# A change to a kernel

A Trainium2 kernel in Tile for eight cores. Each change is traced through the code before it is run; then its result is given, and at the end why.

## The inputs

From the reference program:

~~~python
kernel_name = 'mk_adaln_ffn_d1_seqx_r4_ec64cc'
~~~

The reference program's inputs, by name, type and shape, before any split over the cores:

~~~text
x: bfloat16 [64, 64, 1024]
cond_128: bfloat16 [64, 128]
fside_S_0: bfloat16 [64]
L0_cond_weight: bfloat16 [64, 16, 9]
L0_cond_c_weight: bfloat16 [64, 128]
L0_ffn_gate_w: bfloat16 [1025, 3]
L0_ffn_gate_b: bfloat16 [3]
L0_ffn_w1: bfloat16 [3, 1024, 1024]
L0_ffn_b1: bfloat16 [3, 1024]
L0_ffn_w2: bfloat16 [3, 1024, 1024]
L0_ffn_b2: bfloat16 [3, 1024]
~~~

## The kernel

This version passes the check below.

~~~python
import numpy as np
from concourse import mybir, bass
BF = mybir.dt.bfloat16
F32 = mybir.dt.float32
ALU = mybir.AluOpType
ACT = mybir.ActivationFunctionType
AX = mybir.AxisListType
def input_shard_spec():
    ax = ("core_a", "core_b", "hbm")
    return {"x": (ax, None, None), "cond_128": (ax, None)}
def kernel(tc, ins, outs):
    nc = tc.nc
    x, cond, cbias = ins["x"], ins["cond_128"], ins["fside_S_0"]
    cw, ccw = ins["L0_cond_weight"], ins["L0_cond_c_weight"]
    gw, gb = ins["L0_ffn_gate_w"], ins["L0_ffn_gate_b"]
    w1, b1, w2, b2 = ins["L0_ffn_w1"], ins["L0_ffn_b1"], ins["L0_ffn_w2"], ins["L0_ffn_b2"]
    out = outs[0]
    ident_d = nc.inline_tensor(np.eye(128, dtype=np.float32), name="ident_c")
    with tc.sbuf_pool(name="cst", bufs=1) as cst, tc.sbuf_pool(name="wk", bufs=2) as wk:
        wd = cst.tile([64, 2, 144], BF, name="wd")
        nc.gpsimd.memset(wd[:], 0.0)
        xp = cst.tile([128, 4, 1040], BF, name="xp")
        nc.gpsimd.memset(xp[:, :, 0:4], 0.0)
        nc.gpsimd.memset(xp[:, :, 1028:1040], 0.0)
        ident = cst.tile([128, 128], BF, name="ident")
        identf = cst.tile([128, 128], F32, name="identf")
        nc.sync.dma_start(out=identf[:], in_=ident_d[:])
        nc.vector.tensor_copy(ident[:], identf[:])
        for g in range(4):
            nc.scalar.dma_start(out=wd[16 * g:16 * g + 16, g % 2, :], in_=cw[16 * g:16 * g + 16].rearrange("o i k -> o (i k)"))
        ccn = cst.tile([64, 128], BF, name="ccn")
        nc.scalar.dma_start(out=ccn[:], in_=ccw[:, :])
        cn = cst.tile([8, 128], BF, name="cn")
        nc.scalar.dma_start(out=cn[:], in_=cond[:, :])
        biasb = cst.tile([128, 64], BF, name="biasb")
        nc.scalar.dma_start(out=biasb[:], in_=cbias[:].unsqueeze(0).to_broadcast([128, 64]))
        for p in range(4):
            nc.sync.dma_start(out=xp[:, p, 4:1028], in_=x[2 * p:2 * p + 2].rearrange("n c l -> (n c) l"))
        gwm = cst.tile([128, 8, 3], BF, name="gwm")
        nc.scalar.dma_start(out=gwm[:], in_=gw[0:1024, :].rearrange("(m s) e -> m s e", s=8))
        gwl = cst.tile([128, 3], BF, name="gwl")
        nc.scalar.dma_start(out=gwl[:], in_=gw[1024:1025, :].to_broadcast([128, 3]))
        gbb = cst.tile([128, 3], BF, name="gbb")
        nc.scalar.dma_start(out=gbb[:], in_=gb[:].unsqueeze(0).to_broadcast([128, 3]))
        b1b = cst.tile([128, 3, 1024], BF, name="b1b")
        nc.scalar.dma_start(out=b1b[:], in_=b1[:, :].unsqueeze(0).to_broadcast([128, 3, 1024]))
        W1 = [[None] * 2 for _ in range(3)]
        for hf in range(2):
            for e in range(3):
                W1[e][hf] = cst.tile([128, 8, 512], BF, name=f"w1_{e}_{hf}")
                nc.sync.dma_start(out=W1[e][hf][:], in_=w1[e, :, 512 * hf:512 * hf + 512].rearrange("(m s) f -> m s f", s=8))
        b2b = cst.tile([128, 3, 1024], BF, name="b2b")
        nc.scalar.dma_start(out=b2b[:], in_=b2[:, :].unsqueeze(0).to_broadcast([128, 3, 1024]))
        W2 = []
        for e in range(3):
            t = cst.tile([128, 8, 1024], BF, name=f"w2_{e}")
            nc.sync.dma_start(out=t[:], in_=w2[e].rearrange("(j p) d -> p j d", p=128))
            W2.append(t)
        ones = cst.tile([128, 1], F32, name="ones")
        nc.vector.memset(ones[:], 1.0)
        hT = cst.tile([128, 8, 8, 64], BF, name="hT")
        h0lo = cst.tile([128, 8, 8], BF, name="h0lo")
        A = cst.tile([128, 8, 2], F32, name="A")
        ctxb = cst.tile([128, 8, 64], F32, name="ctxb")
        wr = cst.tile([128, 9, 64], BF, name="wr")
        K = cst.tile([128, 4, 3], F32, name="K")
        xb = cst.tile([128, 4, 1024], F32, name="xb")
        with tc.psum_pool(name="pa", bufs=1) as pa:
            wd4 = cst.tile([64, 9, 4, 32], BF, name="wd4")
            wdv = wd[:].rearrange("o c (i k) -> o k (c i)", k=9)
            for r in range(4):
                nc.vector.tensor_copy(wd4[:, :, r, :], wdv)
            for lo, n in ((0, 5), (5, 4)):
                pw = pa.tile([128, 512], F32, name="pw")
                for k in range(lo, lo + n):
                    q = 8 - k
                    nc.tensor.matmul(pw[:, (k - lo) * 64:(k - lo) * 64 + 64], wd4[:, q].rearrange("o r c -> o (r c)"), ident[0:64, 0:64], start=True, stop=True)
                nc.scalar.copy(wr[:, lo:lo + n, :], pw[:, 0:n * 64].rearrange("p (k c) -> p k c", c=64))
            pt = pa.tile([128, 72], F32, name="pt")
            nc.tensor.matmul(pt[:, 0:64], ccn[:], ident[0:64, 0:64], start=True, stop=True)
            nc.tensor.matmul(pt[:, 64:72], cn[:], ident[0:8, 0:8], start=True, stop=True)
            cwT = cst.tile([128, 64], BF, name="cwT")
            nc.vector.tensor_copy(cwT[:], pt[:, 0:64])
            cTb = cst.tile([128, 8, 128], BF, name="cTb")
            nc.vector.tensor_copy(cTb[:], pt[:, 64:72].unsqueeze(2).to_broadcast([128, 8, 128]))
            pc = pa.tile([128, 8, 64], F32, name="pc")
            for n in range(8):
                nc.tensor.matmul(pc[:, n, :], cTb[:, n, :], cwT[:], start=True, stop=True)
            nc.vector.tensor_tensor(out=ctxb[:], in0=pc[:], in1=biasb[:].unsqueeze(1).to_broadcast([128, 8, 64]), op=ALU.add)
            for p in range(4):
                ps = pa.tile([128, 4, 512], F32, name="ps")
                for u in range(16):
                    s0, s1 = max(0, u - 8), min(7, u)
                    for r in range(4):
                        nc.tensor.matmul(
                            ps[:, r, s0 * 32:(s1 + 1) * 32],
                            xp[32 * r:32 * r + 32, p, u:u + 1017:8],
                            wr[32 * r:32 * r + 32, 8 - u + s0:8 - u + s1 + 1, 32 * (r % 2):32 * (r % 2) + 32],
                            start=(u == 0), stop=(u == 15), skip_group_check=True)
                for n2 in range(2):
                    n = 2 * p + n2
                    hv = hT[:, :, n, :].rearrange("p s (h c) -> p h s c", h=2)
                    pv = ps[:, 2 * n2:2 * n2 + 2, 0:256].rearrange("p h (s c) -> p h s c", c=32)
                    for h in range(2):
                        nc.vector.tensor_tensor(
                            out=hv[:, h], in0=pv[:, h],
                            in1=ctxb[:, n, 32 * h:32 * h + 32].unsqueeze(1).to_broadcast([128, 8, 32]), op=ALU.add)
                    nc.vector.scalar_tensor_tensor(
                        out=h0lo[:, n, :], in0=pv[:, 0, :, 0], scalar=ctxb[:, n, 0:1], in1=hT[:, :, n, 0],
                        op0=ALU.add, op1=ALU.subtract)
                    junk = wk.tile([128, 8, 64], BF, name="junk")
                    nc.scalar.activation(junk[:, :, 0:19], hT[:, :, n, 0:19], ACT.Abs, accum_out=A[:, n, 0:1])
                    nc.scalar.activation(junk[:, :, 19:64], hT[:, :, n, 19:64], ACT.Abs, accum_out=A[:, n, 1:2])
        with tc.psum_pool(name="pb", bufs=1) as pb:
            g0 = pb.tile([8, 3], F32, name="g0")
            for s in range(8):
                nc.tensor.matmul(g0[:], hT[:, s, :, 0], gwm[:, s, :], start=(s == 0), stop=False)
            for s in range(8):
                nc.tensor.matmul(g0[:], h0lo[:, :, s], gwm[:, s, :], start=False, stop=(s == 7))
            gs = pb.tile([8, 2], F32, name="gs")
            for j in range(2):
                nc.tensor.matmul(gs[:, j:j + 1], A[:, :, j], ones[:], start=True, stop=True)
            info = cst.tile([8, 8], F32, name="info")
            L = cst.tile([8, 3], F32, name="L")
            d = cst.tile([8, 8], F32, name="d")
            V = nc.vector
            V.tensor_scalar(out=d[:, 0:1], in0=gs[:, 0:1], scalar1=1.0 / (19 * 1024), scalar2=1e-8, op0=ALU.mult, op1=ALU.add)
            V.reciprocal(d[:, 1:2], d[:, 0:1])
            V.scalar_tensor_tensor(out=info[:, 0:1], in0=gs[:, 1:2], scalar=1.0 / (45 * 1024), in1=d[:, 1:2], op0=ALU.mult, op1=ALU.mult)
            V.tensor_tensor(out=L[:], in0=g0[:], in1=gbb[0:8, :], op=ALU.add)
            V.scalar_tensor_tensor(out=L[:], in0=gwl[0:8, :], scalar=info[:, 0:1], in1=L[:], op0=ALU.mult, op1=ALU.add)
            q = cst.tile([8, 2, 3], F32, name="q")
            V.tensor_scalar(out=q[:, 0, 0:1], in0=L[:, 0:1], scalar1=L[:, 1:2], scalar2=None, op0=ALU.is_ge)
            V.tensor_scalar(out=q[:, 0, 1:3], in0=L[:, 0:2], scalar1=L[:, 2:3], scalar2=None, op0=ALU.is_ge)
            V.tensor_scalar(out=q[:, 1, :], in0=q[:, 0, :], scalar1=-1.0, scalar2=1.0, op0=ALU.mult, op1=ALU.add)
            X = cst.tile([8, 3], F32, name="X")
            V.tensor_tensor(out=info[:, 1:2], in0=q[:, 0, 0:1], in1=q[:, 0, 1:2], op=ALU.mult)
            V.tensor_tensor(out=info[:, 3:4], in0=q[:, 1, 1:2], in1=q[:, 1, 2:3], op=ALU.mult)
            V.tensor_tensor(out=X[:, 0:1], in0=q[:, 1, 0:1], in1=q[:, 1, 1:2], op=ALU.mult)
            V.tensor_tensor(out=X[:, 2:3], in0=q[:, 0, 1:2], in1=q[:, 0, 2:3], op=ALU.mult)
            V.tensor_scalar(out=info[:, 2:3], in0=info[:, 1:2], scalar1=info[:, 3:4], scalar2=-1.0, op0=ALU.add, op1=ALU.mult)
            V.tensor_scalar(out=info[:, 2:3], in0=info[:, 2:3], scalar1=1.0, scalar2=None, op0=ALU.add)
            V.tensor_scalar(out=X[:, 1:2], in0=X[:, 0:1], scalar1=X[:, 2:3], scalar2=-1.0, op0=ALU.add, op1=ALU.mult)
            V.tensor_scalar(out=X[:, 1:2], in0=X[:, 1:2], scalar1=1.0, scalar2=None, op0=ALU.add)
            V.tensor_tensor(out=info[:, 4:7], in0=info[:, 1:4], in1=X[:], op=ALU.add)
            V.tensor_scalar(out=info[:, 4:7], in0=info[:, 4:7], scalar1=-1.0, scalar2=1.0, op0=ALU.mult, op1=ALU.add)
            oh = cst.tile([8, 8, 64], F32, name="oh")
            V.tensor_copy(oh[:], identf[0:8, 0:8].unsqueeze(2).to_broadcast([8, 8, 64]))
            pi = pb.tile([128, 4, 8], F32, name="pi")
            LT = pb.tile([128, 4, 3], F32, name="LT")
            for p in range(4):
                nc.tensor.matmul(pi[:, p, 0:7], oh[:, 2 * p:2 * p + 2, :].rearrange("b i c -> b (i c)"), info[:, 0:7], start=True, stop=True)
                for s in range(8):
                    nc.tensor.matmul(LT[:, p, :], hT[:, s, 2 * p:2 * p + 2, :].rearrange("m n c -> m (n c)"), gwm[:, s, :], start=(s == 0), stop=(s == 7))
            ti = cst.tile([128, 4, 8], F32, name="ti")
            V.tensor_copy(ti[:, :, 0:7], pi[:, :, 0:7])
            lg = cst.tile([128, 4, 3], F32, name="lg")
            V.tensor_tensor(out=lg[:], in0=LT[:], in1=gbb[:].unsqueeze(1).to_broadcast([128, 4, 3]), op=ALU.add)
            t3 = cst.tile([128, 4, 3], F32, name="t3")
            bc3 = lambda a: a.to_broadcast([128, 4, 3])
            V.tensor_tensor(out=t3[:], in0=gwl[:].unsqueeze(1).to_broadcast([128, 4, 3]), in1=bc3(ti[:, :, 0:1]), op=ALU.mult)
            V.tensor_tensor(out=lg[:], in0=lg[:], in1=t3[:], op=ALU.add)
            mx = cst.tile([128, 4, 1], F32, name="mx")
            V.tensor_reduce(out=mx[:], in_=lg[:], op=ALU.max, axis=AX.X)
            V.tensor_tensor(out=lg[:], in0=lg[:], in1=bc3(mx[:]), op=ALU.subtract)
            E = cst.tile([128, 4, 3], F32, name="E")
            nc.scalar.activation(E[:], lg[:], ACT.Exp)
            sc = cst.tile([128, 4, 8], F32, name="sc")
            c = lambda i: sc[:, :, i:i + 1]
            e = lambda i: E[:, :, i:i + 1]
            V.tensor_tensor(out=c(0), in0=e(0), in1=e(1), op=ALU.min)
            V.tensor_tensor(out=c(1), in0=e(0), in1=e(1), op=ALU.max)
            V.tensor_tensor(out=c(2), in0=c(1), in1=e(2), op=ALU.min)
            V.tensor_tensor(out=c(4), in0=c(1), in1=e(2), op=ALU.max)
            V.tensor_tensor(out=c(5), in0=c(0), in1=c(2), op=ALU.max)
            V.tensor_reduce(out=c(3), in_=E[:], op=ALU.add, axis=AX.X)
            V.reciprocal(c(3), c(3))
            V.tensor_tensor(out=sc[:, :, 4:6], in0=sc[:, :, 4:6], in1=c(3).to_broadcast([128, 4, 2]), op=ALU.mult)
            V.tensor_tensor(out=c(6), in0=c(4), in1=c(5), op=ALU.add)
            V.tensor_scalar(out=c(6), in0=c(6), scalar1=1e-8, scalar2=None, op0=ALU.add)
            V.reciprocal(c(6), c(6))
            V.tensor_tensor(out=sc[:, :, 4:6], in0=sc[:, :, 4:6], in1=c(6).to_broadcast([128, 4, 2]), op=ALU.mult)
            V.tensor_tensor(out=K[:], in0=ti[:, :, 1:4], in1=bc3(c(4)), op=ALU.mult)
            V.tensor_tensor(out=t3[:], in0=ti[:, :, 4:7], in1=bc3(c(5)), op=ALU.mult)
            V.tensor_tensor(out=K[:], in0=K[:], in1=t3[:], op=ALU.add)
            for p in range(4):
                for ex in range(3):
                    V.scalar_tensor_tensor(out=xb[:, p], in0=b2b[:, ex], scalar=K[:, p, ex:ex + 1], in1=xp[:, p, 4:1028] if ex == 0 else xb[:, p], op0=ALU.mult, op1=ALU.add)
        actT = [cst.tile([128, 8, 128], BF, name=f"actT{i}", tag="actT", bufs=6) for i in range(12)] if False else {}
        with tc.psum_pool(name="pz", bufs=2) as pz:
            for p in range(4):
                for ex in range(3):
                    at = wk.tile([128, 8, 128], BF, name="at", bufs=6)
                    actT[p, ex] = at
                    for hf in range(2):
                        z = pz.tile([128, 512], F32, name="z")
                        for s in range(8):
                            nc.tensor.matmul(z[:], hT[:, s, 2 * p:2 * p + 2, :].rearrange("m n c -> m (n c)"), W1[ex][hf][:, s, :], start=(s == 0), stop=(s == 7))
                        zb = wk.tile([128, 512], F32, name="zb")
                        nc.vector.tensor_tensor(out=zb[:], in0=z[:], in1=b1b[:, ex, 512 * hf:512 * hf + 512], op=ALU.add)
                        a = wk.tile([128, 512], BF, name="a")
                        t = wk.tile([128, 512], F32, name="t")
                        k = K[:, p, ex:ex + 1]
                        if ex == 0:
                            nc.scalar.activation(t[:], zb[:], ACT.Tanh)
                        elif ex == 1:
                            nc.scalar.activation(t[:], zb[:], ACT.Gelu)
                        else:
                            nc.scalar.activation(t[:], zb[:], ACT.Tanh, scale=0.5)
                            nc.vector.tensor_scalar(out=t[:], in0=t[:], scalar1=0.5, scalar2=0.5, op0=ALU.mult, op1=ALU.add)
                            nc.vector.tensor_tensor(out=t[:], in0=t[:], in1=zb[:], op=ALU.mult)
                        nc.vector.tensor_scalar(out=a[:], in0=t[:], scalar1=k, scalar2=None, op0=ALU.mult)
                        tp = pz.tile([128, 4, 128], BF, name="tp")
                        for j in range(4):
                            nc.tensor.transpose(tp[:, j, :], a[:, 128 * j:128 * j + 128], ident[:])
                        nc.vector.tensor_copy(at[:, 4 * hf:4 * hf + 4, :], tp[:])
                ob = wk.tile([128, 1024], BF, name="ob")
                for dh in range(2):
                    o = pz.tile([128, 512], F32, name="o")
                    for ex in range(3):
                        for j in range(8):
                            nc.tensor.matmul(o[:], actT[p, ex][:, j, :], W2[ex][:, j, 512 * dh:512 * dh + 512], start=(ex == 0 and j == 0), stop=(ex == 2 and j == 7))
                    nc.vector.tensor_tensor(out=ob[:, 512 * dh:512 * dh + 512], in0=o[:], in1=xb[:, p, 512 * dh:512 * dh + 512], op=ALU.add)
                every = wk.tile([128, 8, 1024], BF, name="every", bufs=1)
                with tc.collective(replica_groups=[list(range(8))], shared_outs=[every[:]], sems=1) as cc:
                    (recv,) = cc.sems
                    inc = cc.remote_dma_broadcast_einops(every[:], ob[:], remote_sem=recv, repeat="R p f -> S p R f")
                    cc.wait_inc(recv, inc, acquire=[every[:]])
                for r in range(8):
                    nc.sync.dma_start(out=out[8 * r + 2 * p:8 * r + 2 * p + 2].rearrange("n c l -> (n c) l"), in_=every[:, r, :])
~~~

## The check

Each version is built for the chip and then run in the instruction-level simulator with its race detector on. The run must end, and the outputs must be finite and agree with the reference within bounds. A version can fail by a data race, a semaphore race, a deadlock, NaN or inf, wrong values, a read of memory that it has not written, or a refusal by the build. The simulator fills memory that was never written with NaN and refuses most reads of bytes that still belong to an earlier tile. Tile gives a tile its slot at its first write; tiles of one tag take their slots in the order in which the code first writes them, while other ready work may be reordered; a deadlock over slots is found when the kernel is built.

## Change 1, to the kernel above

~~~diff
--- before.py
+++ after.py
@@ -1,5 +1,10 @@
 import numpy as np
 from concourse import mybir, bass
+from concourse.libnrt import TRN2_NUM_CORES_PER_NODE as NODE, PhysicalAddress, get_dma_mask_from_physical, logical_to_physical_core_id
+from concourse.kernels.custom_comms.operand import DstId, remote_transfer
+from concourse.kernels.custom_comms.mesh import tile_mesh_allgather_device
+I32 = mybir.dt.int32
+ET = mybir.EngineType
 BF = mybir.dt.bfloat16
 F32 = mybir.dt.float32
 ALU = mybir.AluOpType
@@ -8,6 +13,24 @@
 def input_shard_spec():
     ax = ("core_a", "core_b", "hbm")
     return {"x": (ax, None, None), "cond_128": (ax, None)}
+def consts():
+    c = np.zeros((128, 192), np.float32)
+    c[:, 0:128] = np.eye(128)
+    c[:, 128:136] = np.arange(8)
+    c[:8, 136:144] = np.triu(np.ones((8, 8)), 1)
+    c[:, 144:152] = 1
+    c[:, 152:161] = [0, 0, 0, 2, 2, 2, 1, 1, 1]
+    c[:8, 161] = np.arange(8)
+    c[:, 162] = np.arange(128) % 64
+    c[:, 163:166] = np.arange(3)
+    c[:, 166:178] = [1, 3, 5, 7] * 3
+    c[:, 178:184] = [0, 0, 0, 6, 0, 0]
+    c[:, 184:192] = np.arange(8) * 512
+    return c
+def cores(arm):
+    lg = arm.logical % NODE
+    ph = lambda q: logical_to_physical_core_id(q, arm.node_id_4, trn_type="TRN2")
+    return lg % 8, ph(lg), lambda r: ph(lg - lg % 8 + r)
 def kernel(tc, ins, outs):
     nc = tc.nc
     x, cond, cbias = ins["x"], ins["cond_128"], ins["fside_S_0"]
@@ -15,17 +38,24 @@
     gw, gb = ins["L0_ffn_gate_w"], ins["L0_ffn_gate_b"]
     w1, b1, w2, b2 = ins["L0_ffn_w1"], ins["L0_ffn_b1"], ins["L0_ffn_w2"], ins["L0_ffn_b2"]
     out = outs[0]
-    ident_d = nc.inline_tensor(np.eye(128, dtype=np.float32), name="ident_c")
+    const_d = nc.inline_tensor(consts(), name="const_c")
+    V = nc.vector
+    OK = "the indices are computed in range"
+    def load_regs(ap, eng, hi):
+        return nc.values_load_multi_w_load_instructions(ap, engines=[eng], min_val=0, max_val=hi, skip_runtime_bounds_check_because=OK)[1]
     with tc.sbuf_pool(name="cst", bufs=1) as cst, tc.sbuf_pool(name="wk", bufs=2) as wk:
+        w1p_cm = tc.sbuf_pool(name="w1p", bufs=1)
+        w1p = w1p_cm.__enter__()
         wd = cst.tile([64, 2, 144], BF, name="wd")
-        nc.gpsimd.memset(wd[:], 0.0)
-        xp = cst.tile([128, 4, 1040], BF, name="xp")
-        nc.gpsimd.memset(xp[:, :, 0:4], 0.0)
-        nc.gpsimd.memset(xp[:, :, 1028:1040], 0.0)
+        V.memset(wd[:], 0.0)
+        xp = cst.tile([128, 4, 1040], BF, name="xp", tag="xp")
+        V.memset(xp[:, :, 0:4], 0.0)
+        V.memset(xp[:, :, 1028:1040], 0.0)
+        ck = cst.tile([128, 192], F32, name="ck")
+        nc.sync.dma_start(out=ck[:], in_=const_d[:])
         ident = cst.tile([128, 128], BF, name="ident")
-        identf = cst.tile([128, 128], F32, name="identf")
-        nc.sync.dma_start(out=identf[:], in_=ident_d[:])
-        nc.vector.tensor_copy(ident[:], identf[:])
+        V.tensor_copy(ident[:], ck[:, 0:128])
+        iota, tri, one8, kc = ck[0:8, 128:136], ck[0:8, 136:144], ck[0:8, 144:152], ck[0:8, 152:161]
         for g in range(4):
             nc.scalar.dma_start(out=wd[16 * g:16 * g + 16, g % 2, :], in_=cw[16 * g:16 * g + 16].rearrange("o i k -> o (i k)"))
         ccn = cst.tile([64, 128], BF, name="ccn")
@@ -33,38 +63,31 @@
         cn = cst.tile([8, 128], BF, name="cn")
         nc.scalar.dma_start(out=cn[:], in_=cond[:, :])
         biasb = cst.tile([128, 64], BF, name="biasb")
-        nc.scalar.dma_start(out=biasb[:], in_=cbias[:].unsqueeze(0).to_broadcast([128, 64]))
+        nc.gpsimd.dma_start(out=biasb[:], in_=cbias[:].unsqueeze(0).to_broadcast([128, 64]))
         for p in range(4):
             nc.sync.dma_start(out=xp[:, p, 4:1028], in_=x[2 * p:2 * p + 2].rearrange("n c l -> (n c) l"))
         gwm = cst.tile([128, 8, 3], BF, name="gwm")
-        nc.scalar.dma_start(out=gwm[:], in_=gw[0:1024, :].rearrange("(m s) e -> m s e", s=8))
+        nc.gpsimd.dma_start(out=gwm[:], in_=gw[0:1024, :].rearrange("(m s) e -> m s e", s=8))
         gwl = cst.tile([128, 3], BF, name="gwl")
-        nc.scalar.dma_start(out=gwl[:], in_=gw[1024:1025, :].to_broadcast([128, 3]))
+        nc.gpsimd.dma_start(out=gwl[:], in_=gw[1024:1025, :].to_broadcast([128, 3]))
         gbb = cst.tile([128, 3], BF, name="gbb")
-        nc.scalar.dma_start(out=gbb[:], in_=gb[:].unsqueeze(0).to_broadcast([128, 3]))
+        nc.gpsimd.dma_start(out=gbb[:], in_=gb[:].unsqueeze(0).to_broadcast([128, 3]))
         b1b = cst.tile([128, 3, 1024], BF, name="b1b")
-        nc.scalar.dma_start(out=b1b[:], in_=b1[:, :].unsqueeze(0).to_broadcast([128, 3, 1024]))
-        W1 = [[None] * 2 for _ in range(3)]
+        nc.gpsimd.dma_start(out=b1b[:], in_=b1[:, :].unsqueeze(0).to_broadcast([128, 3, 1024]))
+        W1 = []
         for hf in range(2):
+            W1.append(w1p.tile([128, 3, 8, 512], BF, name=f"w1_{hf}"))
             for e in range(3):
-                W1[e][hf] = cst.tile([128, 8, 512], BF, name=f"w1_{e}_{hf}")
-                nc.sync.dma_start(out=W1[e][hf][:], in_=w1[e, :, 512 * hf:512 * hf + 512].rearrange("(m s) f -> m s f", s=8))
+                nc.sync.dma_start(out=W1[hf][:, e], in_=w1[e, :, 512 * hf:512 * hf + 512].rearrange("(m s) f -> m s f", s=8))
         b2b = cst.tile([128, 3, 1024], BF, name="b2b")
-        nc.scalar.dma_start(out=b2b[:], in_=b2[:, :].unsqueeze(0).to_broadcast([128, 3, 1024]))
-        W2 = []
-        for e in range(3):
-            t = cst.tile([128, 8, 1024], BF, name=f"w2_{e}")
-            nc.sync.dma_start(out=t[:], in_=w2[e].rearrange("(j p) d -> p j d", p=128))
-            W2.append(t)
+        nc.gpsimd.dma_start(out=b2b[:], in_=b2[:, :].unsqueeze(0).to_broadcast([128, 3, 1024]))
         ones = cst.tile([128, 1], F32, name="ones")
-        nc.vector.memset(ones[:], 1.0)
-        hT = cst.tile([128, 8, 8, 64], BF, name="hT")
+        V.memset(ones[:], 1.0)
+        hT = cst.tile([128, 8, 8, 64], BF, name="hT", tag="hT")
         h0lo = cst.tile([128, 8, 8], BF, name="h0lo")
         A = cst.tile([128, 8, 2], F32, name="A")
         ctxb = cst.tile([128, 8, 64], F32, name="ctxb")
         wr = cst.tile([128, 9, 64], BF, name="wr")
-        K = cst.tile([128, 4, 3], F32, name="K")
-        xb = cst.tile([128, 4, 1024], F32, name="xb")
         with tc.psum_pool(name="pa", bufs=1) as pa:
             wd4 = cst.tile([64, 9, 4, 32], BF, name="wd4")
             wdv = wd[:].rearrange("o c (i k) -> o k (c i)", k=9)
@@ -111,6 +134,10 @@
                     junk = wk.tile([128, 8, 64], BF, name="junk")
                     nc.scalar.activation(junk[:, :, 0:19], hT[:, :, n, 0:19], ACT.Abs, accum_out=A[:, n, 0:1])
                     nc.scalar.activation(junk[:, :, 19:64], hT[:, :, n, 19:64], ACT.Abs, accum_out=A[:, n, 1:2])
+        hs = cst.tile([128, 8, 8, 64], BF, name="hs")
+        info = cst.tile([8, 16], F32, name="info")
+        ir = cst.tile([1, 3, 8], I32, name="ir")
+        ohx = cst.tile([8, 8, 64], F32, name="ohx")
         with tc.psum_pool(name="pb", bufs=1) as pb:
             g0 = pb.tile([8, 3], F32, name="g0")
             for s in range(8):
@@ -120,42 +147,119 @@
             gs = pb.tile([8, 2], F32, name="gs")
             for j in range(2):
                 nc.tensor.matmul(gs[:, j:j + 1], A[:, :, j], ones[:], start=True, stop=True)
-            info = cst.tile([8, 8], F32, name="info")
             L = cst.tile([8, 3], F32, name="L")
             d = cst.tile([8, 8], F32, name="d")
-            V = nc.vector
             V.tensor_scalar(out=d[:, 0:1], in0=gs[:, 0:1], scalar1=1.0 / (19 * 1024), scalar2=1e-8, op0=ALU.mult, op1=ALU.add)
             V.reciprocal(d[:, 1:2], d[:, 0:1])
             V.scalar_tensor_tensor(out=info[:, 0:1], in0=gs[:, 1:2], scalar=1.0 / (45 * 1024), in1=d[:, 1:2], op0=ALU.mult, op1=ALU.mult)
             V.tensor_tensor(out=L[:], in0=g0[:], in1=gbb[0:8, :], op=ALU.add)
             V.scalar_tensor_tensor(out=L[:], in0=gwl[0:8, :], scalar=info[:, 0:1], in1=L[:], op0=ALU.mult, op1=ALU.add)
-            q = cst.tile([8, 2, 3], F32, name="q")
-            V.tensor_scalar(out=q[:, 0, 0:1], in0=L[:, 0:1], scalar1=L[:, 1:2], scalar2=None, op0=ALU.is_ge)
-            V.tensor_scalar(out=q[:, 0, 1:3], in0=L[:, 0:2], scalar1=L[:, 2:3], scalar2=None, op0=ALU.is_ge)
-            V.tensor_scalar(out=q[:, 1, :], in0=q[:, 0, :], scalar1=-1.0, scalar2=1.0, op0=ALU.mult, op1=ALU.add)
-            X = cst.tile([8, 3], F32, name="X")
-            V.tensor_tensor(out=info[:, 1:2], in0=q[:, 0, 0:1], in1=q[:, 0, 1:2], op=ALU.mult)
-            V.tensor_tensor(out=info[:, 3:4], in0=q[:, 1, 1:2], in1=q[:, 1, 2:3], op=ALU.mult)
-            V.tensor_tensor(out=X[:, 0:1], in0=q[:, 1, 0:1], in1=q[:, 1, 1:2], op=ALU.mult)
-            V.tensor_tensor(out=X[:, 2:3], in0=q[:, 0, 1:2], in1=q[:, 0, 2:3], op=ALU.mult)
-            V.tensor_scalar(out=info[:, 2:3], in0=info[:, 1:2], scalar1=info[:, 3:4], scalar2=-1.0, op0=ALU.add, op1=ALU.mult)
-            V.tensor_scalar(out=info[:, 2:3], in0=info[:, 2:3], scalar1=1.0, scalar2=None, op0=ALU.add)
-            V.tensor_scalar(out=X[:, 1:2], in0=X[:, 0:1], scalar1=X[:, 2:3], scalar2=-1.0, op0=ALU.add, op1=ALU.mult)
-            V.tensor_scalar(out=X[:, 1:2], in0=X[:, 1:2], scalar1=1.0, scalar2=None, op0=ALU.add)
-            V.tensor_tensor(out=info[:, 4:7], in0=info[:, 1:4], in1=X[:], op=ALU.add)
-            V.tensor_scalar(out=info[:, 4:7], in0=info[:, 4:7], scalar1=-1.0, scalar2=1.0, op0=ALU.mult, op1=ALU.add)
-            oh = cst.tile([8, 8, 64], F32, name="oh")
-            V.tensor_copy(oh[:], identf[0:8, 0:8].unsqueeze(2).to_broadcast([8, 8, 64]))
-            pi = pb.tile([128, 4, 8], F32, name="pi")
-            LT = pb.tile([128, 4, 3], F32, name="LT")
+            Q = cst.tile([8, 3, 2], F32, name="Q")
+            V.tensor_scalar(out=Q[:, 0, :], in0=L[:, 1:3], scalar1=L[:, 0:1], scalar2=None, op0=ALU.is_le)
+            V.tensor_scalar(out=Q[:, 1:3, 0], in0=L[:, 1:3], scalar1=L[:, 0:1], scalar2=None, op0=ALU.is_gt)
+            V.tensor_scalar(out=Q[:, 1, 1:2], in0=L[:, 1:2], scalar1=L[:, 2:3], scalar2=None, op0=ALU.is_ge)
+            V.tensor_scalar(out=Q[:, 2, 1:2], in0=L[:, 1:2], scalar1=L[:, 2:3], scalar2=None, op0=ALU.is_lt)
+            W = cst.tile([8, 3], F32, name="W")
+            V.tensor_tensor(out=W[:], in0=Q[:, :, 0], in1=Q[:, :, 1], op=ALU.add)
+            V.tensor_tensor(out=info[:, 1:10].rearrange("b (k e) -> b k e", k=3), in0=W[:].unsqueeze(1).to_broadcast([8, 3, 3]),
+                            in1=kc.rearrange("b (k e) -> b k e", k=3), op=ALU.is_equal)
+            X = info[:, 1:4]
+            RC = pb.tile([8, 2, 3], F32, name="RC")
+            nc.tensor.matmul(RC[:, 1, :], one8, X, start=True, stop=True)
+            nc.tensor.matmul(RC[:, 0, :], tri, X, start=True, stop=True)
+            od = cst.tile([8, 3, 4], F32, name="od")
+            P = cst.tile([8, 2, 3], F32, name="P")
+            B = cst.tile([8, 2, 3], F32, name="B")
+            V.tensor_copy(B[:], ck[0:8, 178:184].rearrange("b (k e) -> b k e", k=2))
+            V.tensor_tensor(out=od[:], in0=RC[:, 1, :].unsqueeze(2).to_broadcast([8, 3, 4]), in1=ck[0:8, 166:178].rearrange("b (e k) -> b e k", e=3), op=ALU.is_equal)
+            V.tensor_reduce(out=P[:, 1, :], in_=od[:], op=ALU.add, axis=AX.X)
+            V.tensor_tensor(out=P[:, 0, :], in0=RC[:, 1, :], in1=P[:, 1, :], op=ALU.subtract)
+            for e in range(2):
+                V.tensor_tensor(out=B[:, :, e + 1], in0=B[:, :, e], in1=P[:, :, e], op=ALU.add)
+            lf = cst.tile([8, 3], F32, name="lf")
+            t0 = cst.tile([8, 3], F32, name="t0")
+            t1 = cst.tile([8, 3], F32, name="t1")
+            V.tensor_tensor(out=lf[:], in0=RC[:, 0, :], in1=P[:, 0, :], op=ALU.is_equal)
+            V.tensor_tensor(out=t0[:], in0=lf[:], in1=B[:, 1, :], op=ALU.mult)
+            V.tensor_tensor(out=t1[:], in0=RC[:, 0, :], in1=B[:, 0, :], op=ALU.add)
+            V.tensor_tensor(out=t0[:], in0=t0[:], in1=t1[:], op=ALU.max)
+            V.tensor_tensor(out=t0[:], in0=t0[:], in1=X, op=ALU.mult)
+            V.tensor_reduce(out=d[:, 2:3], in_=t0[:], op=ALU.add, axis=AX.X)
+            oh = cst.tile([8, 8], F32, name="oh")
+            V.tensor_scalar(out=oh[:], in0=iota, scalar1=d[:, 2:3], scalar2=None, op0=ALU.is_equal)
+            rows = pb.tile([1, 3, 8], F32, name="rows")
+            nc.tensor.matmul(rows[:, 0, :], ck[0:8, 161:162], oh[:], start=True, stop=True)
+            V.tensor_copy(ir[:, 0, :], rows[:, 0, :])
+            rn = load_regs(ir[0:1, 0, :], ET.DVE, 7)
+            S = info[:, 10:16].rearrange("b (k e) -> b k e", k=2)
+            Lo = cst.tile([8, 3], F32, name="Lo")
+            V.memset(Lo[:], 0.0)
+            V.tensor_tensor(out=t1[:], in0=X, in1=lf[:], op=ALU.mult)
+            V.tensor_reduce(out=d[:, 3:4], in_=t1[:], op=ALU.add, axis=AX.X)
+            V.tensor_copy(Lo[:, 1:2], X[:, 0:1])
+            V.tensor_scalar(out=Lo[:, 0:1], in0=X[:, 0:1], scalar1=-1.0, scalar2=1.0, op0=ALU.mult, op1=ALU.add)
+            V.scalar_tensor_tensor(out=t1[:], in0=P[:, 1, :], scalar=1.0, in1=Lo[:], op0=ALU.subtract, op1=ALU.add)
+            V.tensor_scalar(out=t1[:], in0=t1[:], scalar1=-1.0, scalar2=None, op0=ALU.mult)
+            V.scalar_tensor_tensor(out=S[:, 0, :], in0=t1[:], scalar=d[:, 3:4], in1=Lo[:], op0=ALU.mult, op1=ALU.add)
+            V.tensor_tensor(out=t1[:], in0=X, in1=S[:, 0, :], op=ALU.add)
+            V.tensor_scalar(out=S[:, 1, :], in0=t1[:], scalar1=-1.0, scalar2=1.0, op0=ALU.mult, op1=ALU.add)
+            sv = cst.tile([8, 2, 3], F32, name="sv")
+            V.tensor_tensor(out=sv[:], in0=S, in1=ck[0:8, 163:166].unsqueeze(1).to_broadcast([8, 2, 3]), op=ALU.mult)
+            V.tensor_reduce(out=d[:, 4:6], in_=sv[:], op=ALU.add, axis=AX.X)
+            for k in range(2):
+                nc.tensor.matmul(rows[:, 1 + k, :], d[:, 4 + k:5 + k], oh[:], start=True, stop=True)
+            V.tensor_copy(ir[:, 1:3, :], rows[:, 1:3, :])
+            re = load_regs(ir[0:1, 1:3, :].rearrange("a k b -> a (k b)"), ET.PE, 2)
+            for q in range(8):
+                V.tensor_copy(hs[:, :, q, :], hT[:, :, bass.ds(rn[q], 1), :].rearrange("m s n c -> m s (n c)"))
+            V.tensor_copy(ohx[:], oh[:].unsqueeze(2).to_broadcast([8, 8, 64]))
+            rd = load_regs(ir[0:1, 1:3, :].rearrange("a k b -> a (k b)"), ET.DVE, 2)
+            rs = load_regs(ir[0:1, 0, :], ET.SP, 7)
+            sa, sb = load_regs(ir[0:1, 2, 6:8], ET.SP, 2)
+        lhs = lambda p, s: hs[:, s, 2 * p:2 * p + 2, :].rearrange("m n c -> m (n c)")
+        one = lambda ap: ap.rearrange("m a f -> m (a f)")
+        b1m = cst.tile([128, 1024], BF, name="b1m")
+        for h, r in ((0, sa), (1, sb)):
+            nc.sync.dma_start(out=b1m[64 * h:64 * h + 64, :], in_=b1[bass.ds(r, 1), :].to_broadcast([64, 1024]))
+        w1x = [w1p.tile([128, 8, 512], BF, name=f"w1x{hf}", tag="w1x") for hf in range(1)]
+        def load_w1x(hf):
+            if hf:
+                w1x.append(w1p.tile([128, 8, 512], BF, name=f"w1x{hf}", tag="w1x"))
+            nc.sync.dma_start(out=w1x[hf][:], in_=w1[bass.ds(sb, 1), :, 512 * hf:512 * hf + 512].rearrange("a (m s) f -> m (a s) f", s=8))
+        load_w1x(0)
+        W2 = []
+        for dh in range(2):
+            W2.append(cst.tile([128, 3, 8, 512], BF, name=f"w2_{dh}"))
+            for e in range(3):
+                nc.sync.dma_start(out=W2[dh][:, e], in_=w2[e, :, 512 * dh:512 * dh + 512].rearrange("(j p) d -> p j d", p=128))
+        xr = []
+        for p in range(4):
+            xr.append(wk.tile([128, 1024], BF, name="xr", bufs=4))
+            for h in range(2):
+                nc.sync.dma_start(out=xr[p][64 * h:64 * h + 64, :], in_=x[bass.ds(rs[2 * p + h], 1)].rearrange("n c l -> (n c) l"))
+        w2x = []
+        for dh, (tag, w) in enumerate((("hT", 512), ("xp", 520))):
+            w2x.append(cst.tile([128, 8, w], BF, name=f"w2x{dh}", tag=tag))
+            nc.sync.dma_start(out=w2x[dh][:, :, 0:512], in_=w2[bass.ds(sb, 1), :, 512 * dh:512 * dh + 512].rearrange("a (j p) d -> p (a j) d", p=128))
+        K = cst.tile([128, 4, 3], F32, name="K")
+        C = cst.tile([128, 4, 2, 3], F32, name="C")
+        C2 = cst.tile([128, 4, 2], F32, name="C2")
+        ti = cst.tile([128, 4, 16], F32, name="ti")
+        rowf = cst.tile([128, 4], F32, name="rowf")
+        LT = {}
+        def token_gates(pz):
+            gt = pz.tile([128, 4, 32], F32, name="gt")
+            pi = gt[:, :, 0:17]
             for p in range(4):
-                nc.tensor.matmul(pi[:, p, 0:7], oh[:, 2 * p:2 * p + 2, :].rearrange("b i c -> b (i c)"), info[:, 0:7], start=True, stop=True)
+                oc = ohx[:, 2 * p:2 * p + 2, :].rearrange("b i c -> b (i c)")
+                nc.tensor.matmul(gt[:, p, 0:16], oc, info[:, 0:16], start=True, stop=True)
+                nc.tensor.matmul(gt[:, p, 16:17], oc, ck[0:8, 161:162], start=True, stop=True)
                 for s in range(8):
-                    nc.tensor.matmul(LT[:, p, :], hT[:, s, 2 * p:2 * p + 2, :].rearrange("m n c -> m (n c)"), gwm[:, s, :], start=(s == 0), stop=(s == 7))
-            ti = cst.tile([128, 4, 8], F32, name="ti")
-            V.tensor_copy(ti[:, :, 0:7], pi[:, :, 0:7])
+                    nc.tensor.matmul(gt[:, p, 20:23], lhs(p, s), gwm[:, s, :], start=(s == 0), stop=(s == 7))
+            V.tensor_copy(ti[:], gt[:, :, 0:16])
+            V.scalar_tensor_tensor(out=rowf[:], in0=gt[:, :, 16], scalar=64.0, in1=ck[:, 162:163].to_broadcast([128, 4]), op0=ALU.mult, op1=ALU.add)
             lg = cst.tile([128, 4, 3], F32, name="lg")
-            V.tensor_tensor(out=lg[:], in0=LT[:], in1=gbb[:].unsqueeze(1).to_broadcast([128, 4, 3]), op=ALU.add)
+            V.tensor_tensor(out=lg[:], in0=gt[:, :, 20:23], in1=gbb[:].unsqueeze(1).to_broadcast([128, 4, 3]), op=ALU.add)
             t3 = cst.tile([128, 4, 3], F32, name="t3")
             bc3 = lambda a: a.to_broadcast([128, 4, 3])
             V.tensor_tensor(out=t3[:], in0=gwl[:].unsqueeze(1).to_broadcast([128, 4, 3]), in1=bc3(ti[:, :, 0:1]), op=ALU.mult)
@@ -180,51 +284,129 @@
             V.tensor_scalar(out=c(6), in0=c(6), scalar1=1e-8, scalar2=None, op0=ALU.add)
             V.reciprocal(c(6), c(6))
             V.tensor_tensor(out=sc[:, :, 4:6], in0=sc[:, :, 4:6], in1=c(6).to_broadcast([128, 4, 2]), op=ALU.mult)
-            V.tensor_tensor(out=K[:], in0=ti[:, :, 1:4], in1=bc3(c(4)), op=ALU.mult)
-            V.tensor_tensor(out=t3[:], in0=ti[:, :, 4:7], in1=bc3(c(5)), op=ALU.mult)
+            V.tensor_tensor(out=K[:], in0=ti[:, :, 4:7], in1=bc3(c(4)), op=ALU.mult)
+            V.tensor_tensor(out=t3[:], in0=ti[:, :, 7:10], in1=bc3(c(5)), op=ALU.mult)
             V.tensor_tensor(out=K[:], in0=K[:], in1=t3[:], op=ALU.add)
-            for p in range(4):
-                for ex in range(3):
-                    V.scalar_tensor_tensor(out=xb[:, p], in0=b2b[:, ex], scalar=K[:, p, ex:ex + 1], in1=xp[:, p, 4:1028] if ex == 0 else xb[:, p], op0=ALU.mult, op1=ALU.add)
-        actT = [cst.tile([128, 8, 128], BF, name=f"actT{i}", tag="actT", bufs=6) for i in range(12)] if False else {}
-        with tc.psum_pool(name="pz", bufs=2) as pz:
-            for p in range(4):
-                for ex in range(3):
-                    at = wk.tile([128, 8, 128], BF, name="at", bufs=6)
-                    actT[p, ex] = at
-                    for hf in range(2):
-                        z = pz.tile([128, 512], F32, name="z")
-                        for s in range(8):
-                            nc.tensor.matmul(z[:], hT[:, s, 2 * p:2 * p + 2, :].rearrange("m n c -> m (n c)"), W1[ex][hf][:, s, :], start=(s == 0), stop=(s == 7))
-                        zb = wk.tile([128, 512], F32, name="zb")
-                        nc.vector.tensor_tensor(out=zb[:], in0=z[:], in1=b1b[:, ex, 512 * hf:512 * hf + 512], op=ALU.add)
-                        a = wk.tile([128, 512], BF, name="a")
-                        t = wk.tile([128, 512], F32, name="t")
-                        k = K[:, p, ex:ex + 1]
-                        if ex == 0:
-                            nc.scalar.activation(t[:], zb[:], ACT.Tanh)
-                        elif ex == 1:
-                            nc.scalar.activation(t[:], zb[:], ACT.Gelu)
+            V.tensor_tensor(out=C[:], in0=ti[:, :, 10:16].rearrange("t p (k e) -> t p k e", k=2), in1=K[:].unsqueeze(2).to_broadcast([128, 4, 2, 3]), op=ALU.mult)
+            V.tensor_scalar(out=C2[:], in0=C[:, :, :, 2], scalar1=0.5, scalar2=None, op0=ALU.mult)
+        every = cst.tile([128, 8, 4], F32, name="every")
+        rowi = cst.tile([128, 8, 4], I32, name="rowi")
+        rowj = cst.tile([128, 2, 8], I32, name="rowj")
+        def share_rows():
+            tile_mesh_allgather_device(tc, every[:], rowf[:], "R p f -> S p R f", replica_groups=[list(range(8))])
+            V.tensor_tensor(out=every[:], in0=every[:], in1=ck[:, 184:192].unsqueeze(2).to_broadcast([128, 8, 4]), op=ALU.add)
+            V.tensor_copy(rowi[:], every[:])
+            for dh in range(2):
+                V.tensor_scalar(out=rowj[:, dh, :], in0=every[:, :, 3], scalar1=2.0, scalar2=float(dh), op0=ALU.mult, op1=ALU.add)
+        actT = {(p, k): cst.tile([128, 8, 128], BF, name=f"at{p}{k}") for p in range(4) for k in range(2)}
+        units = [(hf, p, k) for hf in range(2) for p in range(4) for k in range(2)]
+        zt, at = {}, {}
+        pz_cm = tc.psum_pool(name="pz", bufs=2)
+        pz = pz_cm.__enter__()
+        def l1_mm(u):
+            hf, p, k = u
+            z = zt[u] = pz.tile([128, 512], F32, name="z", bufs=3)
+            for s in range(8):
+                st = dict(start=(s == 0), stop=(s == 7))
+                if (p, k) == (3, 1):
+                    st["skip_group_check"] = True
+                    nc.tensor.matmul(z[0:64, :], hs[:, s, 6, :], one(W1[hf][:, bass.ds(re[8 + 6], 1), s, :]), **st)
+                    nc.tensor.matmul(z[64:128, :], hs[:, s, 7, :], w1x[hf][:, s, :], **st)
+                else:
+                    nc.tensor.matmul(z[:], lhs(p, s), one(W1[hf][:, bass.ds(re[8 * k + 2 * p], 1), s, :]), **st)
+        def l1_act(u):
+            hf, p, k = u
+            f = slice(512 * hf, 512 * hf + 512)
+            zb = wk.tile([128, 512], F32, name="zb")
+            bias = b1m[:, f] if (p, k) == (3, 1) else one(b1b[:, bass.ds(rd[8 * k + 2 * p], 1), f])
+            V.tensor_tensor(out=zb[:], in0=zt[u][:], in1=bias, op=ALU.add)
+            use = {0: (0, 1), 1: (1, 2)}[k] if p < 3 else (0, 1, 2)
+            a = None
+            for n, e in enumerate(use):
+                t = wk.tile([128, 512], BF, name="t", bufs=3)
+                c = C[:, p, k, e:e + 1]
+                if e == 2:
+                    c2 = C2[:, p, k:k + 1]
+                    nc.scalar.activation(t[:], zb[:], ACT.Tanh, scale=0.5)
+                    V.tensor_scalar(out=t[:], in0=t[:], scalar1=c2, scalar2=c2, op0=ALU.mult, op1=ALU.add)
+                    o = wk.tile([128, 512], BF, name="a", bufs=3)
+                    V.tensor_tensor(out=o[:], in0=t[:], in1=zb[:], op=ALU.mult)
+                    if n:
+                        V.tensor_tensor(out=o[:], in0=o[:], in1=a[:], op=ALU.add)
+                    a = o
+                else:
+                    nc.scalar.activation(t[:], zb[:], ACT.Tanh if e == 0 else ACT.Gelu)
+                    o = wk.tile([128, 512], BF, name="a", bufs=3)
+                    if n:
+                        V.scalar_tensor_tensor(out=o[:], in0=t[:], scalar=c, in1=a[:], op0=ALU.mult, op1=ALU.add)
+                    else:
+                        V.tensor_scalar(out=o[:], in0=t[:], scalar1=c, scalar2=None, op0=ALU.mult)
+                    a = o
+            at[u] = a
+        def l1_tr(u):
+            hf, p, k = u
+            tp = pz.tile([128, 4, 128], BF, name="tp")
+            for j in range(4):
+                nc.tensor.transpose(tp[:, j, :], at[u][:, 128 * j:128 * j + 128], ident[:])
+            nc.scalar.copy(actT[p, k][:, 4 * hf:4 * hf + 4, :], tp[:])
+        LAG = 2
+        for i, u in enumerate(units):
+            if i == 7 + LAG:
+                load_w1x(1)
+            l1_mm(u)
+            if i == 0:
+                token_gates(pz)
+                share_rows()
+            l1_act(u)
+            if i >= LAG:
+                l1_tr(units[i - LAG])
+        w1p_cm.__exit__(None, None, None)
+        chunks = [(0, 0, 1024), (1, 0, 1024), (2, 0, 1024), (3, 0, 512), (3, 512, 512)]
+        with tc.sbuf_pool(name="rvp", bufs=1) as rvp:
+            rv = [[rvp.tile([128, n], BF, name=f"rv{i}_{r}") for r in range(1, 8)] for i, (p, lo, n) in enumerate(chunks)]
+            with tc.collective(replica_groups=[list(range(8))], shared_outs=[t[:] for l in rv for t in l], sems=len(chunks)) as cc:
+                def send(i, src):
+                    p, lo, n = chunks[i]
+                    for arm in tc.SwitchCoreId([ET.Pool], n=4 * NODE):
+                        r, ps, of = cores(arm)
+                        if r:
+                            pa = PhysicalAddress.from_phys(of(0))
+                            cc.remote_dma_fused([remote_transfer(dst_ids=[DstId(rid=pa.rid, pnc=pa.pnc)], dma_engine_mask=get_dma_mask_from_physical(ps, of(0)),
+                                                                 remote_sem=cc.sems[i].sem, src=src, dst=rv[i][r - 1][:])])
                         else:
-                            nc.scalar.activation(t[:], zb[:], ACT.Tanh, scale=0.5)
-                            nc.vector.tensor_scalar(out=t[:], in0=t[:], scalar1=0.5, scalar2=0.5, op0=ALU.mult, op1=ALU.add)
-                            nc.vector.tensor_tensor(out=t[:], in0=t[:], in1=zb[:], op=ALU.mult)
-                        nc.vector.tensor_scalar(out=a[:], in0=t[:], scalar1=k, scalar2=None, op0=ALU.mult)
-                        tp = pz.tile([128, 4, 128], BF, name="tp")
-                        for j in range(4):
-                            nc.tensor.transpose(tp[:, j, :], a[:, 128 * j:128 * j + 128], ident[:])
-                        nc.vector.tensor_copy(at[:, 4 * hf:4 * hf + 4, :], tp[:])
-                ob = wk.tile([128, 1024], BF, name="ob")
-                for dh in range(2):
-                    o = pz.tile([128, 512], F32, name="o")
+                            if i == 0:
+                                cc.wait_entry_barrier(synchronizes=[src])
+                            total = sum(bin(get_dma_mask_from_physical(of(q), ps)).count("1") for q in range(1, 8))
+                            cc.wait_inc(cc.sems[i], total, acquire=[t[:] for t in rv[i]])
+                            dst = out[:, :, :].rearrange("n c l -> (n c) l") if n == 1024 else out[:, :, :].rearrange("n c (h l) -> (n c h) l", h=2)
+                            for q in range(8):
+                                ix = rowi[:, q, p:p + 1] if n == 1024 else rowj[:, lo // 512, q:q + 1]
+                                w = nc.gpsimd.indirect_dma_start(dst[:], bass.IndirectOffsetOnAxis(ap=ix, axis=0), rv[i][q - 1][:] if q else src, None)
+                                tc.add_to_no_dep_group("rows", w.ins)
+                                tc.declare_no_dep(w.ins, group="rows", reason="each rank, position and half writes rows of its own")
+                late = list(units[-LAG:])
+                for p in range(4):
+                    xb = wk.tile([128, 1024], F32, name="xb")
                     for ex in range(3):
+                        V.scalar_tensor_tensor(out=xb[:], in0=b2b[:, ex], scalar=K[:, p, ex:ex + 1], in1=xr[p][:] if ex == 0 else xb[:], op0=ALU.mult, op1=ALU.add)
+                    ob = wk.tile([128, 1024], BF, name="ob")
+                    for dh in range(2):
+                        sl = slice(512 * dh, 512 * dh + 512)
+                        o = pz.tile([128, 512], F32, name="o")
                         for j in range(8):
-                            nc.tensor.matmul(o[:], actT[p, ex][:, j, :], W2[ex][:, j, 512 * dh:512 * dh + 512], start=(ex == 0 and j == 0), stop=(ex == 2 and j == 7))
-                    nc.vector.tensor_tensor(out=ob[:, 512 * dh:512 * dh + 512], in0=o[:], in1=xb[:, p, 512 * dh:512 * dh + 512], op=ALU.add)
-                every = wk.tile([128, 8, 1024], BF, name="every", bufs=1)
-                with tc.collective(replica_groups=[list(range(8))], shared_outs=[every[:]], sems=1) as cc:
-                    (recv,) = cc.sems
-                    inc = cc.remote_dma_broadcast_einops(every[:], ob[:], remote_sem=recv, repeat="R p f -> S p R f")
-                    cc.wait_inc(recv, inc, acquire=[every[:]])
-                for r in range(8):
-                    nc.sync.dma_start(out=out[8 * r + 2 * p:8 * r + 2 * p + 2].rearrange("n c l -> (n c) l"), in_=every[:, r, :])
+                            nc.tensor.matmul(o[:], actT[p, 0][:, j, :], one(W2[dh][:, bass.ds(re[2 * p], 1), j, :]), start=(j == 0), stop=False, skip_group_check=True)
+                        for j in range(8):
+                            st = dict(start=False, stop=(j == 7), skip_group_check=True)
+                            if p < 3:
+                                nc.tensor.matmul(o[:], actT[p, 1][:, j, :], one(W2[dh][:, bass.ds(re[8 + 2 * p], 1), j, :]), **st)
+                            else:
+                                nc.tensor.matmul(o[0:64, :], actT[p, 1][:, j, 0:64], one(W2[dh][:, bass.ds(re[8 + 6], 1), j, :]), **st)
+                                nc.tensor.matmul(o[64:128, :], actT[p, 1][:, j, 64:128], w2x[dh][:, j, 0:512], **st)
+                        if late:
+                            l1_tr(late.pop(0))
+                        V.tensor_tensor(out=ob[:, sl], in0=o[:], in1=xb[:, sl], op=ALU.add)
+                        if p == 3:
+                            send(3 + dh, ob[:, sl])
+                    if p < 3:
+                        send(p, ob[:])
+        pz_cm.__exit__(None, None, None)
~~~

### Trace

1. Inventory, in diff order.
- Imports, `consts()` [128,192] and `cores()` are added.
- `identf` becomes `ck`; memsets move to VectorE; broadcast loads move to the gpsimd queue.
- `W1` becomes two tiles in a new pool `w1p`; the old `W2` loads, `K` and `xb` move.
- `hs`, `info` (16 columns), `ir` and `ohx` are added. Pool `pb` now holds `g0`, `gs`, `RC`, `rows`.
- Sorting arithmetic and register loads for DVE, PE and SP are added.
- `b1m`, `w1x`, `xr` and `w2x` are loaded at run-time indices; `w2x` reuses tags `hT` and `xp`.
- Gates move into pool `pz` as `gt`; row numbers are all-gathered.
- Layer 1 runs 16 units with `LAG = 2`; `z` has 3 slots, `t` and `a` 3.
- `w1p` closes and `rvp` opens; five chunks go to rank 0, which scatters rows.

2. SBUF bytes per partition, rounded to 32.
- `cst` through `ctxb`: 33,440. Adding `wr`, `wd4`, `cwT`, `cTb`, `hs`: 47,264. Adding `info`, `ir`, `ohx`: 49,472.
- Small sort tiles bring 49,920, `b1m` 51,968, `W2` 101,120, the gate and row tiles 102,272, the eight `actT` 118,656.
- `wk`: 2,048 + 4,096 + 3,072 + 3,072 + 8,192 + 8,192 + 4,096 = 32,768.
- `w1p`: 49,152 + 8,192 = 57,344. `rvp`: 7 × (3 × 2,048 + 2 × 1,024) = 57,344.
- The sum is 208,768 against about 212,992. The printed tiles fit; scratch inside `tile_mesh_allgather_device` is not printed.

3. PSUM banks. `pa` takes 1 + 1 + 1 + 4 = 7; `pb` takes 4. In `pz`, `z` takes 3, `tp` 2, `o` 2, and `gt = pz.tile([128, 4, 32], F32, name="gt")` is created once in a pool of `bufs=2`. Counting one slot for the single tile gives 8 banks; counting two gives 9, over the 8 that the Trainium skill's PSUM page gives. Which count the builder uses is not visible. Only one `gt` is ever live, so the tiles need 8. The question remains as a build risk.

4. Is the order computation right?
- `Q` sums give `W` = 2 for the best expert, 1 for the second, 0 for the worst. `kc` compares with 0, 2, 1, so columns 1:4 are the unused expert, 4:7 the best, 7:10 the second. `K` reads 4:7 and 7:10, which agrees.
- `tri` has ones above the diagonal, so `RC[:, 0]` counts earlier samples of the class; `RC[:, 1]` is the class size. Odd sizes number 0 or 2, since 8 is even.
- Example sizes 3, 3, 2: the even parts are 2, 2, 2; bases 0, 2, 4; leftovers go to 6 and 7 through `B[:, 1]`. Every position is taken once.

5. Do the expert choices fit? For a paired sample, `S[:, 0]` is expert 0 unless that is unused, then 1; `S[:, 1]` is the other used one. For a leftover, `t1` = 1 − P − Lo, so `S[:, 0]` is the expert of even size, which both leftovers use, and `S[:, 1]` may differ. Positions 6 and 7 therefore share `re[6]` for k = 0 and split for k = 1, where `w1x`, `w2x` and `b1m[64:128]` follow `sb`. Pairs 0 to 2 use `(0, 1)` or `(1, 2)`; pair 3 tries all three with zero coefficients. Right for every size mix.

6. First writes before reads. `info` columns 0, 1:10 and 10:16 are all written. `ti` copies 16 columns of `gt`, all written by the first matmul of each p; column 16 and 20:23 have their own matmuls. `hs` gets all eight q. `B` is filled from `ck`, then columns 1 and 2 for both k. `w2x` under tag `hT` is written only after the `hs` copies and earlier `hT` readers release it; `xp` is read last by the convolution, as the residual now comes from `xr`. Nothing stale is read.

7. Accumulation flags. Unit (3,1) writes `z[0:64]` and `z[64:128]`, each with its own `start`. The Trainium skill's PSUM page clears bits per bank and quadrant, so the halves, in different quadrants, do not disturb each other. In `o`, the first matmul starts over 128 partitions and the half-outputs add with `start=False`: bits are set, so they accumulate. In `gt`, a start clears bits only after earlier groups have finished.

8. Slots of `a`. At unit 2, results of units 0 and 1 are held and one slot is free. The second `a` of unit 2 needs unit 0 released by `l1_tr(units[0])`, traced after `l1_act`. Does that deadlock? The transpose depends only on unit 0's data and `tp`; PE does not wait on unit 2's activation, and other ready work may be reordered. Unit 14 needs three `a` tiles, and the first is freed by the second's addition. Units 14 and 15 are transposed in `late` during p = 0, before p = 3 reads them. No cycle.

9. `load_w1x(1)` comes at i = 9; the first `w1x` is last read at unit 7, already traced, and the new one is first read at unit 15. Its wait on SP holds no load that unit 7 needs.

10. Rows. `rowf` = 64 × sample + t mod 64, plus 512 per rank, matches `(n c)`. `rowj` = 2 × row + half matches `(n c h)`. `DstId` names rank 0 and `dst` is `rv[i][r - 1]`, which rank 0 reads as `rv[i][q - 1]`. The five chunks have separate semaphores, and waited totals sum the senders' masks.

11. Can remote data land in rank 0 while `W1` is still read there? `rvp` reuses `w1p`'s bytes. They are declared in `shared_outs`, and rank 0 issues `cc.wait_entry_barrier(synchronizes=[src])` at chunk 0. How the senders' side is gated inside `remote_dma_fused` is not printed. `declare_no_dep` is limited to group "rows", whose destinations are disjoint by step 10. The other ranks no longer write `out`; how it is gathered is not shown.

12. Forecast. Arithmetic, slots, aliasing and flags close. The riskiest access is the remote write into reused `w1p` space, closed on the printed side by `shared_outs` and the entry barrier. The chief remaining doubt is the ninth bank of step 3, a refusal by the build if `gt` is charged twice. A pass is the likelier outcome.

Verdict before the run: it passes the check (chance of passing: 64 in 100).

### Result

The version was refused by the build.

~~~text
ValueError: Not enough space for pool "pz" with 18 kb per partition, max_allocated=0 in MemoryType.PSUM. There was 8 banks left
Pool allocated at kernel.py:335
~~~

## Trying a fix

Step 3 named this risk. The message's 18 kb for `pz` are nine 2 KiB banks: `z` 3, `tp` 2, `o` 2 and `gt` 2 under `bufs=2`, with 8 left. The single `gt` tile needs one slot, so it must be given `bufs=1`.

~~~diff
--- before.py
+++ after.py
@@ -249,5 +249,5 @@
         LT = {}
         def token_gates(pz):
-            gt = pz.tile([128, 4, 32], F32, name="gt")
+            gt = pz.tile([128, 4, 32], F32, name="gt", bufs=1)
             pi = gt[:, :, 0:17]
             for p in range(4):
~~~

With one slot for `gt`, pool `pz` needs 3 + 2 + 2 + 1 = 8 banks, exactly what is left. `token_gates` is called once, so no later tile waits for that slot and no new cycle arises. The doubt lies in code the refusal kept from being reached: the SBUF total of 208,768 bytes plus the scratch of the all-gather, and the ordering of the remote writes into `rvp`. A pass is somewhat likelier than a failure. Chance of passing: 66 in 100.

The patched version passed the check.

The run confirms that with `gt` at one slot the pool fits and the rest of the version meets the check; the patched version was not run on a chip. The patch cures the fault, adds no order and keeps every part of the change. It gives up only the second slot of `gt`, which nothing used, since `token_gates` is called once. With all 8 banks taken, `pz` has no room for another tag.

## Why change 1 failed

The deciding rule is that a tag is charged its full slot count, the pool's `bufs` unless the tile names its own, however many of its tiles are ever live. It follows from the pool's declaration, and the refused build bears it out. Before the change, the same `bufs=2` covered `z`, `tp` and `o` alone, 6 banks, and the gate tiles lay in `pb`, a pool with `bufs=1`.

On a chip. The build refuses this version, so no program exists and nothing reaches a chip.

The trace in hindsight. Step 3 went wrong. It formed both counts, "counting two gives 9", and left the choice open as "not visible", leaning on "Only one `gt` is ever live". Liveness was taken as a reason for the smaller charge. The printed code points the other way: the same step had already counted `tp` and `o` at two from the pool's default, and step 2 did the same for `zb`, `xb` and `ob` in `wk`.

Step 12 then forecast a pass with that sum unresolved.

Step 12 also calls the remote write into reused `w1p` space closed on the printed side by `shared_outs` and the entry barrier, while step 11 says that the senders' side is not printed; the trace did not establish that closure. The patched version keeps those lines and passed the check.

To carry over. When a change adds a tag to a pool, charge that tag the pool's `bufs` unless its tile names its own, even if the tile is created once. In PSUM, round each slot up to whole banks and compare the sum over the pools open at the same time with 8.
